# A change to a kernel

A Trainium2 kernel in Tile for eight cores. Each change is traced through the code before it is run; then its result is given, and at the end why.

## The inputs

From the reference program:

~~~python
kernel_name = 'mk_prb_d1_jaxref_r4_551a56'
~~~

The reference program's inputs, by name, type and shape, before any split over the cores:

~~~text
L0_attn_x: bfloat16 [8, 1024, 512]
L0_attn_Wq: bfloat16 [256, 512]
L0_attn_Wk: bfloat16 [256, 512]
L0_attn_Wv: bfloat16 [512, 512]
L0_attn_Wog: bfloat16 [512, 512]
L0_attn_Wig: bfloat16 [8, 512]
L0_attn_big: bfloat16 [8]
L0_attn_Wfg: bfloat16 [8, 512]
L0_attn_bfg: bfloat16 [8]
L0_attn_gamma: bfloat16 [8, 64]
L0_attn_Wout: bfloat16 [512, 512]
L0_ffn_w_gate: bfloat16 [2048, 512]
L0_ffn_w_up: bfloat16 [2048, 512]
L0_ffn_w_down: bfloat16 [512, 2048]
~~~

## The kernel

This version passes the check below.

~~~python
import concourse.bass as bass
from concourse import mybir
from concourse.libnrt import PhysicalAddress, get_dma_mask_from_physical, logical_to_physical_core_id
F32 = mybir.dt.float32
BF = mybir.dt.bfloat16
ACT = mybir.ActivationFunctionType
OP = mybir.AluOpType
AX = mybir.AxisListType
EN = mybir.EngineType
PS = bass.MemoryType.PSUM
T, D, H, FF = 1024, 512, 8, 2048
NTB = 8
LN_EPS, EPS, CAP = 1e-5, 1e-6, 15.0
CUTS = {7: (0, 256, 512)}
PIECES = [(tb, slice(lo, hi)) for tb in range(NTB) for lo, hi in zip(CUTS.get(tb, (0, 512)), CUTS.get(tb, (0, 512))[1:])]
ORDERED = {EN.PE, EN.Activation, EN.DVE, EN.Pool, EN.SP}
def input_shard_spec():
    return {"L0_attn_x": (("core_a", "core_b", "hbm"), None, None)}
def kernel(tc, ins, outs):
    nc = tc.nc
    x = ins["L0_attn_x"]
    out = outs[0]
    V, S, G, P = nc.vector, nc.scalar, nc.gpsimd, nc.tensor
    ld, tr = nc.sync.dma_start, nc.sync.dma_start_transpose
    with (
        tc.sbuf_pool(name="const", bufs=1) as cp,
        tc.sbuf_pool(name="wts", bufs=1) as wp,
        tc.sbuf_pool(name="acts", bufs=1) as ap,
        tc.sbuf_pool(name="work", bufs=2) as wk,
        tc.tile_pool(name="ps_mm", bufs=4, space=PS) as pmm,
        tc.tile_pool(name="ps_att", bufs=2, space=PS) as patt,
        tc.tile_pool(name="ps_sm", bufs=2, space=PS) as psm,
        tc.tile_pool(name="dram", bufs=1, space=bass.MemoryType.DRAM) as dp,
        nc.allow_low_precision("bf16 activations"),
        nc.allow_non_contiguous_dma("small parameter loads"),
    ):
        x_sb = ap.tile([128, NTB, D], BF, name="x_sb")
        xv = x[0, :, :].rearrange("(t p) d -> p t d", p=128)
        wv = wp.tile([128, 4, 512], BF, name="wv")
        wqk = wp.tile([128, 4, 512], BF, name="wqk")
        wog = wp.tile([128, 4, 512], BF, name="wog")
        wgt = wp.tile([128, 4, FF], BF, name="wgt")
        wup = wp.tile([128, 4, FF], BF, name="wup")
        wdn = wp.tile([128, 16, D], BF, name="wdn")
        wout = wp.tile([128, 4, D], BF, name="wout")
        wgT = wp.tile([128, 4, 64], BF, name="wgT")
        xnT = ap.tile([128, 4, T], BF, name="xnT")
        gT = ap.tile([128, 8, 8], F32, name="gT")
        em = ap.tile([128, 8, 8], F32, name="em")
        nge = ap.tile([128, 2, 8], F32, name="nge")
        gend = ap.tile([128, 2, 8], F32, name="gend")
        afac = ap.tile([128, 2, 8], F32, name="afac")
        cf = ap.tile([128, 2, 65], F32, name="cf")
        wg_sb = cp.tile([64, D], BF, name="wg_sb")
        bg = cp.tile([64, 1], BF, name="bg")
        bgf = cp.tile([64, 1], F32, name="bgf")
        gam = cp.tile([128, 4], BF, name="gam")
        gamf = cp.tile([128, 4], F32, name="gamf")
        ident = cp.tile([128, 128], BF, name="ident")
        identf = cp.tile([64, 64], F32, name="identf")
        cen = cp.tile([128, 128], BF, name="cen")
        mhalf = cp.tile([128, 8], F32, name="mhalf")
        cmask = cp.tile([128, 4, 65], F32, name="cmask")
        gd = cp.tile([64, 512], F32, name="gd")
        lend = cp.tile([8, 2], F32, name="lend")
        scr = [dp.tile([4, 8, 128], F32, name=f"scr{hf}") for hf in range(2)]
        recvs = [dp.tile([7, 128, cs.stop - cs.start + 32], BF, name=f"recv{p}") for p, (tb, cs) in enumerate(PIECES)]
        outv = out[:, :, :].rearrange("r (t p) d -> t r p d", p=128)
        st_ = {}
        def ffn_weights(q):
            sl = slice(q * 512, (q + 1) * 512)
            tr(out=wgt[:, :, sl], in_=ins["L0_ffn_w_gate"][sl, :])
            tr(out=wup[:, :, sl], in_=ins["L0_ffn_w_up"][sl, :])
        def ln_stats(tb):
            st = wk.tile([128, 6], F32, name="st")
            V.bn_stats(out=st[:], in_=x_sb[:, tb, :])
            mv = st_["mv", tb] = wk.tile([128, 2], F32, name="mv", bufs=3)
            V.bn_aggr(out=mv[:], in_=st[:])
            rs = st_["rs", tb] = wk.tile([128, 1], F32, name="rs", bufs=3)
            V.tensor_scalar(out=rs[:], in0=mv[:, 1:2], scalar1=LN_EPS, scalar2=None, op0=OP.add)
            G.tensor_tensor(out=rs[:], in0=rs[:], in1=mhalf[:, 0:1], op=OP.pow)
        def ln_apply(tb):
            xn = st_["xn", tb] = wk.tile([128, D], BF, name="xn")
            V.tensor_scalar(out=xn[:], in0=x_sb[:, tb, :], scalar1=st_["mv", tb][:, 0:1], scalar2=st_["rs", tb][:], op0=OP.subtract, op1=OP.mult)
        def ln_transpose(tb, on_act=True):
            pt = psm.tile([128, 4, 128], BF, name="pt", tag="sm")
            xn = st_["xn", tb]
            for kc in range(4):
                P.transpose(out=pt[:, kc, :], in_=xn[:, kc * 128 : (kc + 1) * 128], identity=ident[:])
            put = S.copy if on_act else V.tensor_copy
            put(out=xnT[:, :, tb * 128 : (tb + 1) * 128], in_=pt[:])
        def centre_v(wvn):
            for kc in range(4):
                pc = pmm.tile([128, 512], F32, name="pc", tag="mm")
                for ob in range(4):
                    P.matmul(pc[:, ob * 128 : ob * 128 + 128], lhsT=wvn[:, ob, kc * 128 : kc * 128 + 128], rhs=cen[:], start=True, stop=True)
                if kc % 2:
                    V.tensor_copy(out=wv[:, kc, :], in_=pc[:])
                else:
                    S.copy(out=wv[:, kc, :], in_=pc[:])
        def proj_og(tb):
            po = pmm.tile([128, 512], F32, name="po", tag="mm")
            for kc in range(4):
                P.matmul(po[:], lhsT=xnT[:, kc, tb * 128 : tb * 128 + 128], rhs=wog[:, kc, :], start=kc == 0, stop=kc == 3)
            th = st_["th", tb] = wk.tile([128, 512], BF, name="th", bufs=8)
            S.activation(out=th[:], in_=po[:], func=ACT.Tanh, scale=0.5)
        def proj_v(tb, on_act=True):
            pv = pmm.tile([128, 512], F32, name="pv", tag="mm")
            for kc in range(4):
                P.matmul(pv[:], lhsT=xnT[:, kc, tb * 128 : tb * 128 + 128], rhs=wv[:, kc, :], start=kc == 0, stop=kc == 3)
            put = S.copy if on_act else V.tensor_copy
            put(out=st_["vv", tb][:, :, 0:64], in_=pv[:].rearrange("p (h v) -> p h v", v=64))
        def proj_qk(hf, mb):
            hs = slice(hf * 512, hf * 512 + 512)
            if mb == 0:
                st_["qT", hf] = wk.tile([128, 2, 512], BF, name="qT", bufs=2)
            if mb == 2:
                st_["kT", hf] = wk.tile([128, 2, 512], BF, name="kT", bufs=2)
            pp = pmm.tile([128, 512], F32, name="pp", tag="mm")
            for kc in range(4):
                P.matmul(pp[:], lhsT=wqk[:, kc, mb * 128 : mb * 128 + 128], rhs=xnT[:, kc, hs], start=kc == 0, stop=kc == 3)
            if mb < 2 and hf == 0:
                V.tensor_scalar(out=st_["qT", hf][:, mb, :], in0=pp[:], scalar1=32.0**-0.5, scalar2=None, op0=OP.mult)
            elif mb < 2:
                S.activation(out=st_["qT", hf][:, mb, :], in_=pp[:], func=ACT.Copy, scale=32.0**-0.5)
            else:
                kT, g2 = st_["kT", hf], mb - 2
                S.copy(out=kT[:, g2, :], in_=pp[:])
        def k_rows(c):
            kT = st_["kT", c // 4]
            pk = psm.tile([128, 256], BF, name="pk", tag="sm")
            for g2 in range(2):
                P.transpose(out=pk[:, g2 * 128 : g2 * 128 + 128], in_=kT[:, g2, (c % 4) * 128 : (c % 4) * 128 + 128], identity=ident[:])
            kt = st_["kt", c] = wk.tile([128, 256], BF, name="kt", bufs=2)
            S.copy(out=kt[:], in_=pk[:])
        def gate_weights():
            pw = psm.tile([128, 4, 64], BF, name="pw", tag="sm")
            for kc in range(4):
                P.transpose(out=pw[:, kc, :], in_=wg_sb[:, kc * 128 : (kc + 1) * 128], identity=ident[0:64, 0:64])
            V.tensor_copy(out=wgT[:], in_=pw[:])
            V.tensor_scalar(out=bgf[:], in0=bg[:], scalar1=1.0 / CAP, scalar2=None, op0=OP.mult)
        def gates_a(hf):
            hs = slice(hf * 512, hf * 512 + 512)
            pg = patt.tile([64, 512], F32, name="pg", tag="att")
            for kc in range(4):
                P.matmul(pg[:], lhsT=wgT[:, kc, :], rhs=xnT[:, kc, hs], start=kc == 0, stop=kc == 3)
            ti = st_["ti"] = wk.tile([8, 512], F32, name="ti", bufs=1)
            tf = st_["tf"] = wk.tile([8, 512], F32, name="tf", bufs=1)
            S.activation(out=tf[:], in_=pg[32:40, :], func=ACT.Tanh, bias=bgf[32:40, :], scale=1.0 / CAP)
            S.activation(out=ti[:], in_=pg[0:8, :], func=ACT.Tanh, bias=bgf[0:8, :], scale=1.0 / CAP)
            S.activation(out=tf[:], in_=tf[:], func=ACT.Exp, scale=-CAP)
            S.activation(out=tf[:], in_=tf[:], func=ACT.Ln, bias=1.0, scale=1.0)
        def gates_b(hf):
            sp, ti = st_["tf"], st_["ti"]
            lc = st_["lc"] = wk.tile([8, 512], F32, name="lc", bufs=1)
            gt = st_["gt"] = wk.tile([8, 512], F32, name="gt", bufs=1)
            V.tensor_tensor_scan(out=lc[:], data0=sp[:], data1=sp[:], initial=0.0 if hf == 0 else lend[:, 0:1], op0=OP.add, op1=OP.max)
            V.scalar_tensor_tensor(out=gd[0:8, :], in0=ti[:], scalar=CAP, in1=lc[:], op0=OP.mult, op1=OP.add)
            V.tensor_tensor_scan(out=gt[:], data0=gd[0:8, :], data1=gd[0:8, :], initial=0.0 if hf == 0 else lend[:, 1:2], op0=OP.max, op1=OP.max)
        def gates_c(hf):
            lc, gt = st_["lc"], st_["gt"]
            ng = wk.tile([8, 512], F32, name="ng", bufs=1)
            V.tensor_scalar(out=ng[:], in0=gt[:], scalar1=-1.0, scalar2=None, op0=OP.mult)
            ld(out=scr[hf][:].rearrange("c h t -> h c t"), in_=ng[:].rearrange("h (c t) -> h c t", t=128))
            V.tensor_tensor(out=gd[32:40, :], in0=lc[:], in1=gt[:], op=OP.subtract)
            if hf == 0:
                V.tensor_copy(out=lend[:, 0:1], in_=lc[:, 511:512])
                V.tensor_copy(out=lend[:, 1:2], in_=gt[:, 511:512])
            load_nb(4 * hf)
            ne = st_["ne", hf] = wk.tile([128, 2, 4, 128], F32, name="ne", bufs=1)
            for g2 in range(2):
                for j in range(4):
                    ld(out=ne[32 * j : 32 * j + 32, g2], in_=scr[hf][:, 4 * g2 + j, :].unsqueeze(0).to_broadcast([32, 4, 128]))
            load_nb(4 * hf + 1)
        def load_nb(c):
            nb = st_["nb", c] = wk.tile([128, 8, 128], F32, name="nb", bufs=2)
            ld(out=nb[:], in_=scr[c // 4][c % 4].unsqueeze(0).to_broadcast([128, 8, 128]))
        def gates_d(hf):
            pgd = patt.tile([128, 4, 64], F32, name="pgd", tag="att")
            for c in range(4):
                P.transpose(out=pgd[:, c, :], in_=gd[:, c * 128 : (c + 1) * 128], identity=identf[:])
            V.tensor_copy(out=gT[:, 4 * hf : 4 * hf + 4, :], in_=pgd[:, :, 0:8])
            S.activation(out=em[:, 4 * hf : 4 * hf + 4, :], in_=pgd[:, :, 32:40], func=ACT.Exp)
        def decay_ends(hf):
            ne, ec = st_["ne", hf], slice(4 * hf, 4 * hf + 4)
            V.tensor_copy(out=nge[:, :, ec], in_=ne[:, :, :, 127])
            V.tensor_scalar(out=gend[:, :, ec], in0=ne[:, :, :, 127], scalar1=-1.0, scalar2=None, op0=OP.mult)
            lo = max(4 * hf, 1)
            V.tensor_tensor(out=afac[:, :, lo : 4 * hf + 4], in0=nge[:, :, lo : 4 * hf + 4], in1=nge[:, :, lo - 1 : 4 * hf + 3], op=OP.subtract)
            S.activation(out=afac[:, :, lo : 4 * hf + 4], in_=afac[:, :, lo : 4 * hf + 4], func=ACT.Exp)
        def decay_rows(hf, g2):
            if g2 == 0:
                st_["ee", hf] = wk.tile([128, 2, 512], BF, name="ee", bufs=1)
            for c in range(4):
                ca = 4 * hf + c
                if ca:
                    S.activation(out=st_["ee", hf][:, g2, c * 128 : c * 128 + 128], in_=st_["ne", hf][:, g2, c, :], func=ACT.Exp, bias=gend[:, g2, ca - 1 : ca])
        def q_decay(hf, g2):
            if g2 == 0:
                st_["qe", hf] = wk.tile([128, 2, 512], BF, name="qe", bufs=1)
            sl = slice(128 if hf == 0 else 0, 512)
            G.tensor_tensor(out=st_["qe", hf][:, g2, sl], in0=st_["qT", hf][:, g2, sl], in1=st_["ee", hf][:, g2, sl], op=OP.mult)
        def decay(c, h0, h1):
            if h0 == 0:
                st_["dd", c] = wk.tile([128, 8, 128], BF, name="dd", bufs=2)
            dd = st_["dd", c]
            for h in range(h0, h1):
                S.activation(out=dd[:, h, :], in_=st_["nb", c][:, h, :], func=ACT.Exp, bias=gT[:, c, h : h + 1])
            if h1 == H:
                G.affine_select(out=dd[:], in_=dd[:], pattern=[[0, 8], [1, 128]], compare_op=OP.is_ge, fill=0.0, base=0, channel_multiplier=-1)
                if c % 4 < 2:
                    load_nb(c + 2)
                    if c < 2:
                        for q in range(2 * c, 2 * c + 2):
                            tr(out=wdn[:, 4 * q : 4 * q + 4, :], in_=ins["L0_ffn_w_down"][:, q * 512 : (q + 1) * 512])
        def chunk_a(c):
            ts = slice((c % 4) * 128, (c % 4) * 128 + 128)
            dd, qT, kT, kt = st_["dd", c], st_["qT", c // 4], st_["kT", c // 4], st_["kt", c]
            aa = st_["aa", c] = wk.tile([128, 4, 2, 128], BF, name="aa")
            psc = [(patt, psm)[j % 2].tile([128, 2, 128], F32, name="psc", tag=("att", "sm")[j % 2]) for j in range(4)]
            for g2 in range(2):
                for j in range(4):
                    r = slice(32 * j, 32 * j + 32)
                    P.matmul(psc[j][:, g2, :], lhsT=kT[r, g2, ts], rhs=qT[r, g2, ts], start=True, stop=True)
            for j in range(4):
                V.tensor_tensor(out=aa[:, j], in0=psc[j][:], in1=dd[:].rearrange("p (g j) t -> p j g t", j=4)[:, j], op=OP.mult)
            if c < NTB - 1:
                for g2 in range(2):
                    hh = slice(4 * g2, 4 * g2 + 4)
                    kw = st_["kw", c, g2] = wk.tile([128, 4, 32], BF, name="kw")
                    G.tensor_tensor(out=kw[:], in0=kt[:, g2 * 128 : g2 * 128 + 128].rearrange("p (h d) -> p h d", d=32), in1=dd[:, hh, 127:128].to_broadcast([128, 4, 32]), op=OP.mult)
        def chunk_b(c):
            ts = slice((c % 4) * 128, (c % 4) * 128 + 128)
            vv, th = st_["vv", c], st_["th", c]
            dn = st_["dn", c] = wk.tile([128, 8], F32, name="dn")
            ss = st_["ss", c] = wk.tile([128, 8], F32, name="ss")
            hn = st_["hn", c] = wk.tile([128, 8, 64], F32, name="hn")
            for g2 in range(2):
                hh = slice(4 * g2, 4 * g2 + 4)
                aa = st_["aa", c]
                pn = psm.tile([128, 4, 65], F32, name="pn", tag="sm")
                if c:
                    P.matmul(pn[:].rearrange("p h v -> p (h v)"), lhsT=st_["qe", c // 4][:, g2, ts], rhs=st_["cm", c - 1][:, g2, :], start=True, stop=False, skip_group_check=True)
                for j in range(4):
                    P.matmul(pn[:, j, :], lhsT=aa[:, j, g2, :], rhs=vv[:, 4 * g2 + j, :], start=c == 0, stop=True, skip_group_check=True)
                sq = wk.tile([128, 4, 64], BF, name="sq")
                for j in range(4):
                    S.activation(out=sq[:, j, :], in_=pn[:, j, 0:64], func=ACT.Square, accum_out=ss[:, 4 * g2 + j : 4 * g2 + j + 1])
                V.tensor_tensor(out=dn[:, hh], in0=pn[:, :, 64], in1=em[:, c, hh], op=OP.max)
                V.scalar_tensor_tensor(out=dn[:, hh], in0=pn[:, :, 64], scalar=-1.0, in1=dn[:, hh], op0=OP.mult, op1=OP.max)
                V.scalar_tensor_tensor(out=hn[:, hh, :], in0=th[:].rearrange("p (h v) -> p h v", v=64)[:, hh, :], scalar=1.0, in1=pn[:, :, 0:64], op0=OP.add, op1=OP.mult)
            if c < NTB - 1:
                pst = st_["pst", c] = patt.tile([128, 2, 65], F32, name="pst", tag="att")
                for g2 in range(2):
                    for j in range(4):
                        P.matmul(pst[32 * j : 32 * j + 32, g2, :], lhsT=st_["kw", c, g2][:, j, :], rhs=vv[:, 4 * g2 + j, :], start=True, stop=True)
        def chunk_c(c):
            dn = st_["dn", c]
            if c < NTB - 1:
                cm = st_["cm", c] = wk.tile([128, 2, 260], BF, name="cm")
                pst = st_["pst", c]
                for g2 in range(2):
                    if c == 0:
                        V.tensor_copy(out=cf[:, g2, :], in_=pst[:, g2, :])
                    else:
                        V.scalar_tensor_tensor(out=cf[:, g2, :], in0=cf[:, g2, :], scalar=afac[:, g2, c : c + 1], in1=pst[:, g2, :], op0=OP.mult, op1=OP.add)
                    G.tensor_tensor(out=cm[:, g2, :].rearrange("p (h v) -> p h v", v=65), in0=cf[:, g2, :].unsqueeze(1).to_broadcast([128, 4, 65]), in1=cmask[:], op=OP.mult)
            ss = st_["ss", c]
            V.tensor_scalar(out=dn[:], in0=dn[:], scalar1=EPS, scalar2=None, op0=OP.add)
            d2 = wk.tile([128, 8], F32, name="d2")
            V.scalar_tensor_tensor(out=d2[:], in0=dn[:], scalar=EPS, in1=dn[:], op0=OP.mult, op1=OP.mult)
            V.scalar_tensor_tensor(out=d2[:], in0=ss[:], scalar=1.0 / 64, in1=d2[:], op0=OP.mult, op1=OP.add)
            rr = st_["rr", c] = wk.tile([128, 8], F32, name="rr")
            G.tensor_tensor(out=rr[:], in0=d2[:], in1=mhalf[:], op=OP.pow)
        def chunk_d(c):
            ho = st_["ho", c] = wk.tile([128, 8, 64], BF, name="ho")
            st_["last", c] = G.tensor_tensor(out=ho[:], in0=st_["hn", c][:], in1=st_["rr", c][:].unsqueeze(2).to_broadcast([128, 8, 64]), op=OP.mult)
        def chunk_e(c):
            ph = patt.tile([128, 4, 128], BF, name="ph", tag="att")
            hof = st_["ho", c][:].rearrange("p h v -> p (h v)")
            for vb in range(4):
                P.transpose(out=ph[:, vb, :], in_=hof[:, vb * 128 : vb * 128 + 128], identity=ident[:])
            hoT = st_["hoT", c] = wk.tile([128, 4, 128], BF, name="hoT", bufs=5)
            S.copy(out=hoT[:], in_=ph[:])
        def ffn_up(hf, hb):
            hs = slice(hf * 512, hf * 512 + 512)
            gg = st_["gg", hf, hb] = wk.tile([128, 512], BF, name="gg", bufs=18)
            pg = pmm.tile([128, 512], F32, name="pgate", tag="mm")
            for kc in range(4):
                P.matmul(pg[:], lhsT=wgt[:, kc, hb * 128 : hb * 128 + 128], rhs=xnT[:, kc, hs], start=kc == 0, stop=kc == 3)
            pu = pmm.tile([128, 512], F32, name="pup", tag="mm")
            for kc in range(4):
                P.matmul(pu[:], lhsT=wup[:, kc, hb * 128 : hb * 128 + 128], rhs=xnT[:, kc, hs], start=kc == 0, stop=kc == 3)
            tg = wk.tile([128, 512], F32, name="tg")
            S.activation(out=tg[:], in_=pg[:], func=ACT.Tanh, scale=0.5)
            t1 = wk.tile([128, 512], F32, name="t1")
            V.scalar_tensor_tensor(out=t1[:], in0=tg[:], scalar=1.0, in1=pg[:], op0=OP.add, op1=OP.mult)
            V.tensor_tensor(out=gg[:], in0=t1[:], in1=pu[:], op=OP.mult)
        def ffn_pair(q, pair):
            hs = slice(q * 256, q * 256 + 256)
            gg = st_["gp", q, pair] = wk.tile([128, 2, 256], BF, name="gp", tag="gg", bufs=18)
            ps = []
            for w, nm in ((wgt, "pgate"), (wup, "pup")):
                pt = pmm.tile([128, 2, 256], F32, name=nm, tag="mm")
                for i in range(2):
                    hb = 2 * pair + i
                    for kc in range(4):
                        P.matmul(pt[:, i, :], lhsT=w[:, kc, hb * 128 : hb * 128 + 128], rhs=xnT[:, kc, hs], start=kc == 0, stop=kc == 3)
                ps.append(pt)
            tg = wk.tile([128, 2, 256], F32, name="tg")
            S.activation(out=tg[:], in_=ps[0][:], func=ACT.Tanh, scale=0.5)
            t1 = wk.tile([128, 2, 256], F32, name="t1")
            V.scalar_tensor_tensor(out=t1[:], in0=tg[:], scalar=1.0, in1=ps[0][:], op0=OP.add, op1=OP.mult)
            V.tensor_tensor(out=gg[:], in0=t1[:], in1=ps[1][:], op=OP.mult)
        def gated(tb, hb):
            if tb < 4:
                return st_["gg", 0, hb][:, tb * 128 : tb * 128 + 128]
            return st_["gp", tb // 2, hb // 2][:, hb % 2, (tb % 2) * 128 : (tb % 2) * 128 + 128]
        def down(tb, part):
            if part == 0:
                st_["py", tb] = pmm.tile([128, 512], F32, name="py", tag="mm")
            py = st_["py", tb]
            for hb in range(8 * part, 8 * part + 8):
                P.matmul(py[:], lhsT=gated(tb, hb), rhs=wdn[:, hb, :], start=hb == 0, stop=False)
            if part == 1:
                for vb in range(4):
                    P.matmul(py[:], lhsT=st_["hoT", tb][:, vb, :], rhs=wout[:, vb, :], start=False, stop=vb == 3)
                y = x_sb[:, tb, :]
                V.scalar_tensor_tensor(out=y, in0=py[:], scalar=0.5, in1=y, op0=OP.mult, op1=OP.add)
        def down_cols(tb, part):
            cs = slice(CUTS[tb][part], CUTS[tb][part + 1])
            py = pmm.tile([128, cs.stop - cs.start], F32, name="pyc", tag="mm")
            for hb in range(16):
                P.matmul(py[:], lhsT=gated(tb, hb), rhs=wdn[:, hb, cs], start=hb == 0, stop=False)
            for vb in range(4):
                P.matmul(py[:], lhsT=st_["hoT", tb][:, vb, :], rhs=wout[:, vb, cs], start=False, stop=vb == 3)
            y = x_sb[:, tb, cs]
            V.scalar_tensor_tensor(out=y, in0=py[:], scalar=0.5, in1=y, op0=OP.mult, op1=OP.add)
        def gamma():
            V.tensor_copy(out=gamf[:], in_=gam[:])
            for vb in range(4):
                V.tensor_scalar(out=wout[:, vb, :], in0=wout[:, vb, :], scalar1=gamf[:, vb : vb + 1], scalar2=None, op0=OP.mult)
        def opening(pieces):
            land = [recvs[p][:] for p in pieces]
            return tc.collective(replica_groups=[list(range(8))], shared_outs=land, sems=len(pieces), alternate_barrier_sems=0 not in pieces)
        def gather(cc, pieces, first, enter):
            land = [recvs[p][:] for p in pieces]
            rows = {p: recvs[p][:, :, 0 : PIECES[p][1].stop - PIECES[p][1].start] for p in pieces}
            for arm in tc.SwitchCoreId([EN.Pool, EN.SP]):
                rank = arm.logical % 8
                root = logical_to_physical_core_id(arm.logical - rank, arm.node_id_4, trn_type="TRN2")
                if rank == 0:
                    if enter:
                        cc.wait_entry_barrier(synchronizes=land)
                    inc = 0
                    for r in range(1, 8):
                        peer = logical_to_physical_core_id(arm.logical + r, arm.node_id_4, trn_type="TRN2")
                        inc += bin(get_dma_mask_from_physical(peer, root)).count("1")
                    for k, p in enumerate(pieces):
                        tb, cs = PIECES[p]
                        ld(out=outv[tb][0][:, cs], in_=x_sb[:, tb, cs])
                        cc.wait_inc(cc.sems[first + k], inc, acquire=[land[k]])
                        ld(out=outv[tb][1:8][:, :, cs], in_=rows[p])
                else:
                    pa = PhysicalAddress.from_phys(root, node_id=arm.node_id_4)
                    mask = get_dma_mask_from_physical(arm.pa.phys, root)
                    for k, p in enumerate(pieces):
                        tb, cs = PIECES[p]
                        cc.remote_dma(rows[p][rank - 1], x_sb[:, tb, cs], remote_sem=cc.sems[first + k], pid=pa.pnc, routing_id=pa.rid, dma_engine_mask=mask)
        slots = [(ffn_up, 0, hb) for hb in range(16)] + [(down, tb, p) for tb in range(4) for p in range(2)]
        slots += [(ffn_pair, 2, p) for p in range(8)] + [(down, tb, p) for tb in (4, 5) for p in range(2)]
        slots += [(ffn_pair, 3, p) for p in range(8)] + [(down, 6, p) for p in range(2)] + [(down_cols, 7, p) for p in range(2)]
        beside = {k: [] for k in range(len(slots))}
        behind = {k: [] for k in range(len(slots))}
        def at(k, f, *a):
            beside[k].append((f, a))
        start = [3, 7, 11, 15, 25, 29, 33, 37]
        at(2, k_rows, 0)
        for c in range(NTB):
            a = start[c]
            at(a, chunk_a, c)
            if c in (0, 4):
                at(a - 2, decay, c, 0, 4)
                at(a - 1, decay, c, 4, 8)
            if c % 4 < 3:
                at(a, decay, c + 1, 0, 3)
            if c == 4:
                at(a - 1, k_rows, c)
            at(a + 1, chunk_b, c)
            if c % 4 < 3:
                at(a + 1, decay, c + 1, 3, 5)
                at(a + 2, decay, c + 1, 5, 8)
                at(a + 3, k_rows, c + 1)
            at(a + 2, chunk_c, c)
            at(a + 3, chunk_d, c)
            behind[a + 4].append((chunk_e, (c,)))
        at(1, decay_ends, 0)
        at(3, decay_rows, 0, 0)
        at(4, decay_rows, 0, 1)
        at(4, q_decay, 0, 0)
        at(5, q_decay, 0, 1)
        at(13, gamma)
        for mb in range(4):
            at(17 + mb, proj_qk, 1, mb)
        behind[17].append((gates_a, (1,)))
        at(19, gates_b, 1)
        at(19, gates_c, 1)
        behind[20].append((gates_d, (1,)))
        at(22, decay_ends, 1)
        at(23, decay_rows, 1, 0)
        at(24, decay_rows, 1, 1)
        at(24, q_decay, 1, 0)
        at(25, q_decay, 1, 1)
        def run(lo, hi):
            for k in range(lo, hi):
                for f, a in beside[k]:
                    f(*a)
                f, *a = slots[k]
                f(*a)
                for f, a in behind[k]:
                    f(*a)
        with tc.manual_schedule(engines=ORDERED):
            warm = wk.tile([128, 512], BF, name="warm", tag="tg")
            V.memset(warm[:], 0.0)
            pwarm = pmm.tile([128, 512], F32, name="pwarm", tag="mm")
            for _ in range(8):
                P.matmul(pwarm[:], lhsT=warm[:, 0:128], rhs=warm[:], start=True, stop=True)
            V.memset(ident[:], 1.0)
            V.memset(mhalf[:], -0.5)
            G.affine_select(out=ident[:], in_=ident[:], pattern=[[-1, 128]], compare_op=OP.is_equal, fill=0.0, base=0, channel_multiplier=1)
            for tb in range(NTB):
                vv = st_["vv", tb] = wk.tile([128, 8, 65], BF, name="vv", bufs=8)
                G.memset(vv[:, :, 64:65], 1.0)
            V.memset(wg_sb[:], 0.0)
            V.memset(bg[:], 0.0)
            V.memset(cen[:], 0.0)
            V.memset(cen[0:64, 0:64], -1.0 / 64)
            V.memset(cen[64:128, 64:128], -1.0 / 64)
            V.tensor_tensor(out=cen[:], in0=cen[:], in1=ident[:], op=OP.add)
            wvn = wk.tile([128, 4, 512], BF, name="wvn", tag="ne", bufs=1)
            ld(out=x_sb[:, 0, :], in_=xv[:, 0, :])
            ld(out=wvn[:], in_=ins["L0_attn_Wv"][:, :].rearrange("(b p) d -> p b d", p=128))
            ld(out=x_sb[:, 1, :], in_=xv[:, 1, :])
            tr(out=wog[:], in_=ins["L0_attn_Wog"][:, :])
            for tb in range(2, 6):
                ld(out=x_sb[:, tb, :], in_=xv[:, tb, :])
            ld(out=wg_sb[0:8, :], in_=ins["L0_attn_Wig"][:, :])
            ld(out=wg_sb[32:40, :], in_=ins["L0_attn_Wfg"][:, :])
            ld(out=bg[0:8, :], in_=ins["L0_attn_big"][:].rearrange("(p o) -> p o", o=1))
            ld(out=bg[32:40, :], in_=ins["L0_attn_bfg"][:].rearrange("(p o) -> p o", o=1))
            tr(out=wqk[:, :, 0:256], in_=ins["L0_attn_Wq"][:, :])
            tr(out=wqk[:, :, 256:512], in_=ins["L0_attn_Wk"][:, :])
            for tb in range(6, NTB):
                ld(out=x_sb[:, tb, :], in_=xv[:, tb, :])
            ld(out=gam[:], in_=ins["L0_attn_gamma"][:, :].flatten().rearrange("(b p) -> p b", p=128))
            ffn_weights(0)
            ffn_weights(1)
            ln_stats(0)
            ln_apply(0)
            ln_stats(1)
            centre_v(wvn)
            ln_transpose(0)
            for tb in range(NTB):
                if tb < 6:
                    ln_apply(tb + 1)
                    ln_stats(tb + 2)
                proj_v(tb, tb not in (4, 5))
                if tb < 7:
                    ln_transpose(tb + 1, tb != 4)
                proj_og(tb)
                if tb == 2:
                    V.memset(identf[:], 1.0)
                    G.affine_select(out=identf[:], in_=identf[:], pattern=[[-1, 64]], compare_op=OP.is_equal, fill=0.0, base=0, channel_multiplier=1)
                    G.memset(cmask[:], 0.0)
                    for j in range(4):
                        G.memset(cmask[32 * j : 32 * j + 32, j, :], 1.0)
                    G.memset(gd[:], 0.0)
                if tb == 2:
                    gate_weights()
                if tb == 3:
                    gates_a(0)
                if tb == 4:
                    proj_qk(0, 0)
                if tb == 5:
                    ln_apply(7)
                    gates_b(0)
                    gates_c(0)
                    proj_qk(0, 1)
                if tb == 6:
                    proj_qk(0, 2)
                if tb == 7:
                    gates_d(0)
                    proj_qk(0, 3)
            ffn_weights(2)
            ffn_weights(3)
            tr(out=wout[:], in_=ins["L0_attn_Wout"][:, :])
            run(0, 19)
            with opening(range(0, 4)) as cc:
                run(19, 26)
                gather(cc, range(0, 4), 0, True)
            run(26, 30)
            with opening(range(4, len(PIECES))) as cc:
                run(30, 42)
                gather(cc, range(4, 6), 0, True)
                run(42, len(slots))
                gather(cc, range(6, len(PIECES)), 2, False)
~~~

## The check

Each version is built for the chip and then run in the instruction-level simulator with its race detector on. The run must end, and the outputs must be finite and agree with the reference within bounds. A version can fail by a data race, a semaphore race, a deadlock, NaN or inf, wrong values, a read of memory that it has not written, or a refusal by the build. The simulator fills memory that was never written with NaN and refuses most reads of bytes that still belong to an earlier tile. Tile gives a tile its slot at its first write; tiles of one tag take their slots in the order in which the code first writes them, while other ready work may be reordered; a deadlock over slots is found when the kernel is built. The race detector takes semaphore waits and drains, with what follows from them, as order. Queue order serves between TensorE's matmuls and transposes, except in the row-tile case below; on another engine it does not order a compute instruction's write after an earlier compute instruction's read, whatever the distance. It also counts as data races, when nothing orders them, two engines on one PSUM bank and 32-partition quadrant, reads included; two matmuls from different row tiles of one tiling mode into one bank and quadrant; and two Pool instructions in which different Q7 cores both read or both write the same 16 partitions, the cores being counted from each operand's start partition. A wait on an engine's compute instruction covers its earlier compute instructions. Most reads of SBUF or PSUM bytes last written under another tensor's name are refused, padding included.

## Change 1, to the kernel above

~~~diff
--- before.py
+++ after.py
@@ -80,11 +80,14 @@
             V.tensor_scalar(out=rs[:], in0=mv[:, 1:2], scalar1=LN_EPS, scalar2=None, op0=OP.add)
             G.tensor_tensor(out=rs[:], in0=rs[:], in1=mhalf[:, 0:1], op=OP.pow)
         def ln_apply(tb):
-            xn = st_["xn", tb] = wk.tile([128, D], BF, name="xn")
+            xn = st_["xn", tb] = wk.tile([128, D], BF, name="xn", bufs=4)
             V.tensor_scalar(out=xn[:], in0=x_sb[:, tb, :], scalar1=st_["mv", tb][:, 0:1], scalar2=st_["rs", tb][:], op0=OP.subtract, op1=OP.mult)
         def ln_transpose(tb, on_act=True):
+            xn = st_["xn", tb]
+            if tb >= 4:
+                tr(out=xnT[:, :, tb * 128 : (tb + 1) * 128], in_=xn[:])
+                return
             pt = psm.tile([128, 4, 128], BF, name="pt", tag="sm")
-            xn = st_["xn", tb]
             for kc in range(4):
                 P.transpose(out=pt[:, kc, :], in_=xn[:, kc * 128 : (kc + 1) * 128], identity=ident[:])
             put = S.copy if on_act else V.tensor_copy
@@ -128,6 +131,13 @@
                 S.copy(out=kT[:, g2, :], in_=pp[:])
         def k_rows(c):
             kT = st_["kT", c // 4]
+            if c == 0:
+                every = st_["kts"] = wk.tile([128, 4, 256], BF, name="every", bufs=1)
+                for g2 in range(2):
+                    tr(out=every[:, :, g2 * 128 : g2 * 128 + 128], in_=kT[:, g2, :])
+            if c < 4:
+                st_["kt", c] = st_["kts"][:, c, :]
+                return
             pk = psm.tile([128, 256], BF, name="pk", tag="sm")
             for g2 in range(2):
                 P.transpose(out=pk[:, g2 * 128 : g2 * 128 + 128], in_=kT[:, g2, (c % 4) * 128 : (c % 4) * 128 + 128], identity=ident[:])
@@ -273,11 +283,15 @@
             rr = st_["rr", c] = wk.tile([128, 8], F32, name="rr")
             G.tensor_tensor(out=rr[:], in0=d2[:], in1=mhalf[:], op=OP.pow)
         def chunk_d(c):
-            ho = st_["ho", c] = wk.tile([128, 8, 64], BF, name="ho")
+            ho = st_["ho", c] = wk.tile([128, 8, 64], BF, name="ho", bufs=3)
             st_["last", c] = G.tensor_tensor(out=ho[:], in0=st_["hn", c][:], in1=st_["rr", c][:].unsqueeze(2).to_broadcast([128, 8, 64]), op=OP.mult)
         def chunk_e(c):
+            hof = st_["ho", c][:].rearrange("p h v -> p (h v)")
+            if c < 3:
+                hoT = st_["hoT", c] = wk.tile([128, 4, 128], BF, name="hoT", bufs=5)
+                tr(out=hoT[:], in_=hof)
+                return
             ph = patt.tile([128, 4, 128], BF, name="ph", tag="att")
-            hof = st_["ho", c][:].rearrange("p h v -> p (h v)")
             for vb in range(4):
                 P.transpose(out=ph[:, vb, :], in_=hof[:, vb * 128 : vb * 128 + 128], identity=ident[:])
             hoT = st_["hoT", c] = wk.tile([128, 4, 128], BF, name="hoT", bufs=5)
@@ -453,8 +467,6 @@
             for tb in range(6, NTB):
                 ld(out=x_sb[:, tb, :], in_=xv[:, tb, :])
             ld(out=gam[:], in_=ins["L0_attn_gamma"][:, :].flatten().rearrange("(b p) -> p b", p=128))
-            ffn_weights(0)
-            ffn_weights(1)
             ln_stats(0)
             ln_apply(0)
             ln_stats(1)
@@ -464,9 +476,11 @@
                 if tb < 6:
                     ln_apply(tb + 1)
                     ln_stats(tb + 2)
+                if 3 <= tb < 6:
+                    ln_transpose(tb + 1)
                 proj_v(tb, tb not in (4, 5))
-                if tb < 7:
-                    ln_transpose(tb + 1, tb != 4)
+                if tb < 3:
+                    ln_transpose(tb + 1)
                 proj_og(tb)
                 if tb == 2:
                     V.memset(identf[:], 1.0)
@@ -483,6 +497,8 @@
                     proj_qk(0, 0)
                 if tb == 5:
                     ln_apply(7)
+                    ln_transpose(7)
+                    ffn_weights(0)
                     gates_b(0)
                     gates_c(0)
                     proj_qk(0, 1)
@@ -491,6 +507,7 @@
                 if tb == 7:
                     gates_d(0)
                     proj_qk(0, 3)
+            ffn_weights(1)
             ffn_weights(2)
             ffn_weights(3)
             tr(out=wout[:], in_=ins["L0_attn_Wout"][:, :])
~~~

### Trace

1. Hunks in order.
 - `ln_apply`: tag `xn` grows from 2 to 4 slots of 1024 B.
 - `ln_transpose`: for `tb >= 4`, PE transposes and the `sm` bank give way to one SP DMA transpose from `xn` into `xnT[:, :, tb*128:...]`.
 - `k_rows`: a new tile `every` [128, 4, 256] BF is filled by two SP transposes at c = 0. `st_["kt", 0..3]` become slices of it.
 - `chunk_d`: `ho` goes from 2 to 3 slots.
 - `chunk_e`: for c < 3 an SP transpose writes `hoT`, and no `att` bank is used.
 - `ffn_weights(0)` moves to tb = 5, `ffn_weights(1)` to after the loop.
 - In the tb loop, `ln_transpose(4..6)` come before `proj_v`, and `ln_transpose(7)` follows `ln_apply(7)`.

2. Space. Growth is 2048 (`xn`) + 2048 (`every`) + 1024 (`ho`) = 5120 B. The new totals are about 66,048 for `wts`, 17,600 for `acts`, 5,100 for `const` and 109,900 for `work`, which has 18 `gg` slots at 18,432, `th` at 8192, `nb` at 8192 and `vv` at 8448. That is near 198,650 B against about 212,800 B, some 14 KB free. Space is not the failure.

3. Is each DMA transpose legal as an operand? The Trainium skill's DMA page asks for an SP or ACT issuer, an SBUF destination, a 2-byte dtype, a partition size that is a multiple of 16 and 32-byte alignment. `tr` is `nc.sync.dma_start_transpose`; all tiles are BF, 128 partitions. Destination offsets: `tb*128*2` = 1024, 1280, 1536, 1792 B, `g2*256` B, and 0 for `hoT`; all are multiples of 32. SBUF as source is not excluded, and that page lists an SBUF to SBUF transpose. The builder's own test of an SBUF source is not printed, so a small doubt stays.

4. Does the layout agree? The form `tr(out=wgt[:, :, sl], in_=W[sl,:])` has in [512, 512] and out [128, 4, 512], so out[p, b, r] = in[r, 128b+p].
 - With `xn` [128, 512], xnT[p, kc, tb*128+t] = xn[t, 128kc+p], which is what the four PE transposes gave.
 - With `kT[:, g2, :]` [128 d, 512 t], every[p, c, g2*128+d] = kT[d, g2, 128c+p]: row p is time within chunk c and the column is the key lane. The PE form gave pk[p, g2*128+d] from columns (c%4)*128 onward, the same.
 - With `hof`, hoT[p, vb, t] = hof[t, 128vb+p], again equal.
 `st_["kt", c]` is a [128, 256] view, and `chunk_a` slices it with `kt[:, g2*128 : g2*128+128]`, a valid 2-D index.

5. Are all columns of `xnT` written before they are read? tb = 3: `ln_apply(4)`, then `ln_transpose(4)`, then `proj_v(3)`; `gates_a(0)` reads only columns 0 to 511. tb = 4: apply 5, transpose 5, `proj_v(4)`. tb = 5: apply 6, transpose 6, `proj_v(5)`, then apply 7 and transpose 7. tb = 6 and 7 read 6 and 7. Blocks 1 to 3 come from tb = 0, 1, 2 under `if tb < 3`, block 0 from the call before the loop. No block is missed or written twice. PE waits on the DMA through Tile's dependency on `xnT`.

6. Is `kT` complete when `every` is filled? `proj_qk(0, 2)` runs at tb = 6 and `proj_qk(0, 3)` at tb = 7, both before `run(0, 19)`; `k_rows(0)` is in slot 2. Both halves are there. Reads at `chunk_a(0)` in slot 3 and later wait for the DMA. `every` has one slot and one life, so no reuse arises. For c >= 4 `kt` keeps its own tag, first written at c = 4.

7. Could the SP queue, held in order, block on something behind it? Its order is: x, `Wv`, `Wog`, `Wq`, `Wk` and small loads, transposes 4, 5, 6, 7, `ffn_weights(0)`, the `scr` store of `gates_c(0)`, `load_nb(0)`, `ne` loads, `load_nb(1)`, weights 1 to 3, `wout`, two `every` transposes (slot 2), `load_nb(2)` and `wdn`, `load_nb(3)` and `wdn` (slot 5), then `hoT` 0, 1, 2 behind slots 7, 11, 15.
 - Transpose 4 waits on DVE's `ln_apply(4)`, whose inputs are `x_sb` (loaded earlier on SP), DVE's own `mv`, and `rs` from Pool. No later SP work is needed.
 - `every` waits on ACT's copies of `kT`, which need `wqk` and `xnT`, both earlier on SP. ACT work before that includes `decay(0, 0, 4)` at slot 1, which needs `nb` 0 and `gT`; `nb` 0 is earlier on SP.
 - `hoT(0)` waits on Pool's `chunk_d(0)` in slot 6, which needs `every`, `nb` and `ee`, all issued earlier. `hoT(2)` waits on slot 14's `chunk_d(2)`; `load_nb(3)`, its only possible rival, came at slot 5.
 No cycle is closed.

8. Slots. `xn(4)` takes a fresh or released slot; with 4 slots, `xn(7)` reuses that of `xn(3)`, released by PE at tb = 2. `ho(3)` in slot 18 reuses `ho(0)`, released when the DMA behind slot 7 completes. `hoT(5)` behind slot 29+4 = 33 needs `hoT(0)`, last read by `down(0, 1)` in slot 17. `hoT(0)` to `hoT(4)` fill five slots in code order.

9. PSUM rotation. Dropped `sm` tiles (`pt` 4 to 7, `pk` 0 to 3) and `att` tiles (`ph` 0 to 2) shift which of two banks follows. `chunk_a` needs two of each; before slot 7, `pst(0)` is read by `chunk_c(0)` in slot 5 and `pn` in slot 4. Each `psc[j]` keeps its own bank, so the four row tiles never meet in a bank. A shifted parity brings no overlap, since live tiles never share a bank.

10. Can two transposing streams meet? Every `tr` is on SP, one stream. Do transposes meet remote writes? The Trainium skill warns that crossbar transposes together with remote writes can hang. `opening(range(0, 4))` follows `run(0, 19)`; the last new transpose is `hoT(2)`, behind slot 15, and `chunk_e(3)`, behind slot 19, stays on PE by `c < 3`. Remote sends are issued from SP after slot 25, as I read it, and the Trainium skill says that Tile serializes transposes against such sends. The handshake inside `tc.collective` is not printed; on the printed order the transposes come first.

11. Weights for the first slots. `ffn_up(0, 0..3)` reads `wgt[:, :, 0:512]`, from `ffn_weights(0)` at tb = 5. `ffn_up(0, 4)` reads weights 1, issued after the loop. `wgt` and `wup` are disjoint slices, written once each.

12. Pool and DVE neighbours are unchanged: `kw` still starts at partition 0 in both inputs, and the deleted PSUM copies leave with the transposes whose waits they carried.

13. Weighing. No ordering, value, slot or space fault was found. The riskiest new access is the SBUF-sourced transpose into `every`, closed by the placing of `at(2, k_rows, 0)` after `proj_qk(0, 3)` and by the matching layout. What remains is the builder's acceptance of an SBUF source and the unseen collective handshake. The forecast is a pass.

Verdict before the run: it passes the check (chance of passing: 77 in 100).

### Result

The version passed the check.

## Why change 1 passed

A near version failed with a data race:

~~~text
   bass_rust.RaceCondition: Serialization hazard on a cycle of cores: each core sends the next a remote DMA, all can be in flight at once, and on each core one crossbar transpose can be in flight together with the DMA that arrives and the one it sends.
   core 0 > core 1: I-1214 (complete once core 1's semaphore $255 >= 10); core 1's transpose I-1259 (complete once core 1's semaphore $119 >= 128)
   core 1 > core 0: I-1214 (complete once core 0's semaphore $255 >= 16); core 0's transpose I-1259 (complete once core 0's semaphore $119 >= 128)
~~~

From that version to this one:

~~~diff
--- before.py
+++ after.py
@@ -288,5 +288,5 @@
         def chunk_e(c):
             hof = st_["ho", c][:].rearrange("p h v -> p (h v)")
-            if c < 4:
+            if c < 3:
                 hoT = st_["hoT", c] = wk.tile([128, 4, 128], BF, name="hoT", bufs=5)
                 tr(out=hoT[:], in_=hof)
~~~

The change is most easily broken in `chunk_e`, by how many chunks take the SP crossbar transpose. With `start = [3, 7, 11, 15, ...]` and `behind[a + 4]`, `chunk_e(0..3)` come behind slots 7, 11, 15 and 19. `run(0, 19)` ends with slot 18, and then `with opening(range(0, 4)) as cc:` begins, with slot 19 inside it. `if c < 3` therefore keeps every DMA transpose ahead of the collective in program order. `chunk_e(3)` stays on TensorE.

The near version has `c < 4`, which adds just one transpose, behind slot 19, after the opening. Its message pairs remote write I-1214 with transpose I-1259 on cores 0 and 1, in both directions. `gather` sends data only from ranks other than 0 to the root, so "core 0 > core 1" cannot be a data send. It is likely the opening's entry signal, and I-1259 must be `hoT(3)`, the only DMA transpose that the passing version lacks.

The rule is in the message, and the Trainium skill's page on debugging hangs states it too: remote writes that can be in flight together must not close a cycle of cores, with a transpose in flight on each core beside the write that arrives and the one it sends. That page measured such overlap as a DMA hang on trn2. Neither version's chip behaviour was run.

The trace in hindsight. The forecast was right. Step 10 decided it: `chunk_e(3)`, behind slot 19, "stays on PE by `c < 3`".
Step 10's "Remote sends are issued from SP after slot 25" can hold, as to the slot, for the data sends only, not for all remote writes: the near version's core 0 sends one to core 1, which no data send does, and it likely leaves at the opening, before slot 19. Its engine is likely wrong too: `gather` lists Pool beside SP in its `SwitchCoreId`, and SP has the `ld` DMAs there; the engine of `cc.remote_dma` itself rests on unprinted lines.
Step 7's "ACT work before that includes `decay(0, 0, 4)` at slot 1" is false: the `kT` copies come at tb = 6 and 7, before slot 1. Its "which need `wqk` and `xnT`, both earlier on SP" is false for `xnT`: `proj_qk(0, 2)` and `proj_qk(0, 3)` read columns 0 to 511, which TensorE transposes and ACT copies still fill.
Step 12's "Pool and DVE neighbours are unchanged" is false: `ln_transpose(5)` loses its DVE `tensor_copy`.
Step 13 ranked `every` as riskiest, not `hoT`.
The pass settles the build's acceptance of SBUF-sourced transposes and, in the simulator, step 10's open handshake.

To carry over. When TensorE transposes become DMA transposes in a multi-core kernel, work out the slot of the last one and check that it falls before the collective is opened, since the opening itself may send remote writes, and not merely before the data sends.
